# Graph-convolution layer followed by a top-two mixture-of-experts feed-forward layer

A Trainium2 kernel in raw Bass, and a series of changes to it. Each change is traced through the code, then its result is given.

The vector engine turns edge endpoints into one-hot rows in a ring inside `zbig`, and the tensor engine sums their products into an adjacency-count matrix that the scalar engine copies out and that is then transposed into `CT`. Two normalized aggregations with a Relu layer between them follow, then a group normalization, a residual and a layer norm whose rows go to `xn_rows`. Gate scores pick two experts per token, and ranks and block tables give each choice a slot in blocks of 224. A loop over the blocks gathers token rows, runs the gated expert network and stores results to `y_rows`, from which the last loop gathers and combines two rows per token. Large buffers are reused under several views, and explicit semaphores between the five engine programs order every reuse.

## The inputs

The reference program's inputs, by name, type and shape:

~~~text
x: float32 [1250, 512]
src: int32 [21250]
dst: int32 [21250]
L0_gnn_W1: float32 [512, 2048]
L0_gnn_b1: float32 [2048]
L0_gnn_W2: float32 [2048, 512]
L0_gnn_b2: float32 [512]
L0_ffn_wg: float32 [512, 16]
L0_ffn_w0: float32 [16, 512, 1024]
L0_ffn_w1: float32 [16, 512, 1024]
L0_ffn_wo: float32 [16, 1024, 512]
~~~

## The kernel

This version passes the check below.

~~~python
from contextlib import ExitStack
import concourse.bass as bass
from concourse import mybir
F32 = mybir.dt.float32
F16 = mybir.dt.float16
I32 = mybir.dt.int32
ALU = mybir.AluOpType
ACT = mybir.ActivationFunctionType
AX_X = mybir.AxisListType.X
P = 128
GROUP = 64
LN_EPS = 1e-5
NORM_EPS = 1e-12
SLOTS = 224
SB = SLOTS - P
NO_NODE = 1300
RING = 4
Y_RING = 3
def gnn_moe_kernel(nc, x, src, dst, W1, b1, W2, b2, wg, w0, w1, wo, out):
    N, D = x.shape
    H = W1.shape[1]
    NE = src.shape[0]
    X, _, M = w0.shape
    NT = -(-N // P)
    NP = NT * P
    LAST = N - (NT - 1) * P
    KT, HT, MT = D // P, H // P, M // P
    G = D // GROUP
    ET = -(-NE // P)
    EB = ET - P
    EFULL = NE // P - P
    EREST = NE - (NE // P) * P
    EC = ET + NT
    BMAX = (2 * N + X * SLOTS) // SLOTS
    NIDX = BMAX + 1
    BPE = -(-N // SLOTS)
    NCH = [(0, 512), (512, 512), (1024, NP - 1024)]
    CCH = [(0, 512), (512, 512), (1024, N - 1024)]
    ZC = 256
    assert NT == 10 and KT == 4 and MT == 8 and 0 < EB <= P and NE > 3 * P
    xn_rows = nc.dram_tensor("xn_rows", [N, D], F32).ap()
    slot_token = nc.dram_tensor("slot_token", [NIDX * SLOTS, 1], I32).ap()
    y_rows = nc.dram_tensor("y_rows", [BMAX * SLOTS, D], F32).ap()
    with ExitStack() as ctx:
        def sb(name, shape, dt=F32):
            return ctx.enter_context(nc.sbuf_tensor(name, shape, dt))
        def sem(name):
            return ctx.enter_context(nc.semaphore(name))
        xt = sb("xt", [P, NT, D])
        xs = sb("xs", [P, NT, D])
        CT = sb("CT", [P, NT, NP])
        aggn = sb("aggn", [P, KT, NP])
        w1big = sb("w1big", [P, KT, H])
        w2big = sb("w2big", [P, HT, D])
        zbig = sb("zbig", [P, HT, ZC])
        xn2 = aggn[:, :, :].rearrange("p k n -> p (k n)").rearrange("p (t d) -> p t d", d=D)
        onehot = zbig[:, :, :].rearrange("p h z -> p (h z)").bitcast(F16)
        OHW = 1408
        assert RING * OHW <= HT * ZC * 2 and N + P <= OHW
        w0s = w1big[:, :, 0:M]
        w1s = w1big[:, :, M:2 * M]
        wos = zbig[:, :, :].rearrange("p h z -> p (h z)").rearrange("p (j d) -> p j d", d=D)
        w2flat = w2big[:, :, :].rearrange("p h d -> p (h d)")
        crow = aggn[:, 0:2, :]
        xT = w2flat[:, 0:KT * SLOTS].rearrange("p (k s) -> p k s", k=KT)
        hT = w2flat[:, 1024:1024 + MT * SLOTS].rearrange("p (m s) -> p m s", m=MT)
        sil = w2flat[:, 3072:3072 + 2 * SLOTS].rearrange("p (m s) -> p m s", m=2)
        grow = w2flat[:, 4096:5120].rearrange("p (a d) -> p a d", a=2)
        ysb = w2flat[:, 5120:6144].rearrange("p (a d) -> p a d", a=2)
        ctflat = CT[:, :, :].rearrange("p k n -> p (k n)")
        zflat = zbig[:, :, :].rearrange("p h z -> p (h z)")
        erow = ctflat[:, 0:4 * P].bitcast(I32).rearrange("p (q e) -> p q e", q=4)
        erowf = ctflat[:, 4 * P:8 * P].rearrange("p (q e) -> p q e", q=4)
        jidx = ctflat[:, 1024:1536].rearrange("p (q j) -> p q j", q=2)
        jval = ctflat[:, 1536:2048].rearrange("p (q j) -> p q j", q=2)
        diag = zflat[:, 0:NP]
        zero_row = zflat[:, 3072:3072 + D]
        assert RING * OHW <= 2 * 3072
        scratch = w2flat[:, 0:5 * D].rearrange("p (a d) -> p a d", a=5)
        xnT = scratch[:, 4, :]
        LW = NT * X
        gate = ctflat[:, 4096:4096 + 12 * LW].rearrange("p (j l) -> p j l", j=12)
        btab = ctflat[0:1, 6144:6144 + 32 * X].rearrange("p (b e) -> p b e", b=32)
        ygath = CT[:, 0:Y_RING, 0:2 * D].rearrange("p r (k d) -> p r k d", k=2)
        iota_n = sb("iota_n", [P, NP], F16)
        ident = sb("ident", [P, P])
        ones = sb("ones", [P, P])
        upper = sb("upper", [P, P])
        ecol = sb("ecol", [P, 2, EC])
        spans = sb("spans", [P, 2, 2])
        rel = sb("rel", [P, 4, NT])
        tlo = sb("tlo", [P, 2, NT])
        span_c = sb("span_c", [P, 4])
        run_table = sb("run_table", [1, 3, 16], I32)
        mv = sb("mv", [P, NT, 2])
        st6 = sb("st6", [P, NT, 6])
        deg = sb("deg", [P, NT])
        small = sb("small", [P, 12, NT])
        dinv = sb("dinv", [P, NT])
        scl = sb("scl", [P, NT])
        dinv_row = sb("dinv_row", [P, NP])
        b1c = sb("b1c", [P, HT])
        b2b = sb("b2b", [P, D])
        wgs = sb("wgs", [P, KT, X])
        nsm = sb("nsm", [P, 8, G])
        c16 = sb("c16", [P, LW])
        valid = sb("valid", [P, NT])
        tok = sb("tok", [P, NT], I32)
        rt = sb("rt", [P, 10, X])
        slotf = sb("slotf", [P, 2, NT])
        sloti = sb("sloti", [P, 2, NT], I32)
        tops = sb("tops", [P, 8, NT])
        bidx = sb("bidx", [1, 32])
        block_expert = sb("block_expert", [1, 34], I32)
        bef = sb("bef", [1, 34])
        zeros_i = sb("zeros_i", [P, 64], I32)
        idx_all = sb("idx_all", [P, 2, NIDX], I32)
        held = sb("held", [P, 2])
        idx_now = sb("idx_now", [P, 2], I32)
        ps = ctx.enter_context(nc.psum_tensor("ps", [P, 8, 512], F32))
        consts = sem("consts")
        zero_set = sem("zero_set")
        y_zeroed = sem("y_zeroed")
        edge_pad, x_pad, crow_pad = sem("edge_pad"), sem("x_pad"), sem("crow_pad")
        ld_edge, ld_x, ld_w1, ld_w2, ld_small = (sem(n) for n in ("ld_edge", "ld_x", "ld_w1", "ld_w2", "ld_small"))
        dve = sem("dve")
        edge_rows = sem("edge_rows")
        edge_cols_t = sem("edge_cols_t")
        rel_ready = sem("rel_ready")
        rel_t = sem("rel_t")
        span_ready = sem("span_ready")
        table_t = sem("table_t")
        table_ready = sem("table_ready")
        oh_ready = sem("oh_ready")
        oh_free = sem("oh_free")
        c_built = sem("c_built")
        c_row = sem("c_row")
        c_trans = sem("c_trans")
        ct_done = sem("ct_done")
        root_in = sem("root_in")
        root_out = sem("root_out")
        diag_ready = sem("diag_ready")
        bcast_ready = sem("bcast_ready")
        xs_ready = sem("xs_ready")
        agg_ps = sem("agg_ps")
        agg_done = sem("agg_done")
        z_ps = sem("z_ps")
        z_done = sem("z_done")
        y_ps = sem("y_ps")
        y_done = sem("y_done")
        o_ps = sem("o_ps")
        o_read = sem("o_read")
        sq_out = sem("sq_out")
        xn_done = sem("xn_done")
        xnT_ps = sem("xnT_ps")
        xnT_done = sem("xnT_done")
        gate_ps = sem("gate_ps")
        st_xn = sem("st_xn")
        exp_in = sem("exp_in")
        exp_out = sem("exp_out")
        routes = sem("routes")
        rank_ps = sem("rank_ps")
        slots_ready = sem("slots_ready")
        blocks_ready = sem("blocks_ready")
        list_zero = sem("list_zero")
        list_done = sem("list_done")
        idx_loaded = sem("idx_loaded")
        idx_ready = sem("idx_ready")
        gath_a, gath_b = sem("gath_a"), sem("gath_b")
        g_trans = sem("g_trans")
        xT_done = sem("xT_done")
        ld_w = [sem(f"ld_wp{i}") for i in range(6)]
        wo_used = sem("wo_used")
        gu_ps = sem("gu_ps")
        silu_done = sem("silu_done")
        h_done = sem("h_done")
        yb_ps = sem("yb_ps")
        yb_done = sem("yb_done")
        st_ya, st_yb = sem("st_ya"), sem("st_yb")
        ygat = [sem(f"ygat{i}") for i in range(Y_RING)]
        comb = sem("comb")
        st_out = sem("st_out")
        w_pieces = [
            (w0s[:, :, 0:M // 2], lambda e: w0[bass.ds(e, 1), :, 0:M // 2].rearrange("o (k p) m -> p (o k) m", p=P)),
            (w1s[:, :, 0:M // 2], lambda e: w1[bass.ds(e, 1), :, 0:M // 2].rearrange("o (k p) m -> p (o k) m", p=P)),
            (w0s[:, :, M // 2:M], lambda e: w0[bass.ds(e, 1), :, M // 2:M].rearrange("o (k p) m -> p (o k) m", p=P)),
            (w1s[:, :, M // 2:M], lambda e: w1[bass.ds(e, 1), :, M // 2:M].rearrange("o (k p) m -> p (o k) m", p=P)),
            (wos[:, 0:MT // 2, :], lambda e: wo[bass.ds(e, 1), 0:M // 2, :].rearrange("o (j p) d -> p (o j) d", p=P)),
            (wos[:, MT // 2:MT, :], lambda e: wo[bass.ds(e, 1), M // 2:M, :].rearrange("o (j p) d -> p (o j) d", p=P)),
        ]
        block = ctx.enter_context(nc.Block())
        @block.sync
        def _(sp):
            sp.wait_ge(edge_pad, 1)
            for q, e in ((2, dst), (0, src)):
                sp.dma_start(erow[:, q, :], e[0:P * P].rearrange("(j p) -> j p", p=P)).then_inc(ld_edge, 16)
                sp.dma_start(erow[0:EFULL, q + 1, :],
                             e[P * P:(P + EFULL) * P].rearrange("(j p) -> j p", p=P)).then_inc(ld_edge, 16)
                if EREST:
                    sp.dma_start(erow[EFULL:EFULL + 1, q + 1, 0:EREST],
                                 e[(P + EFULL) * P:NE].rearrange("(a p) -> a p", a=1)).then_inc(ld_edge, 16)
            sp.wait_ge(x_pad, 1)
            sp.dma_start(xt[:, 0:NT - 1, :], x[0:(NT - 1) * P, :].rearrange("(t p) d -> p t d", p=P)).then_inc(ld_x, 16)
            sp.dma_start(xt[0:LAST, NT - 1, :], x[(NT - 1) * P:N, :]).then_inc(ld_x, 16)
            sp.dma_start(b1c[:, :], b1.rearrange("(h p) -> p h", p=P), allow_slow_non_contiguous=True).then_inc(ld_small, 16)
            sp.dma_start(b2b[:, :], b2.rearrange("(a d) -> a d", a=1).broadcast_to([P, D])).then_inc(ld_small, 16)
            sp.dma_start(wgs[:, :, :], wg.rearrange("(k p) e -> p k e", p=P)).then_inc(ld_small, 16)
            sp.dma_start(w1big[:, :, :], W1.rearrange("(k p) h -> p k h", p=P)).then_inc(ld_w1, 16)
            sp.dma_start(w2big[:, :, :], W2.rearrange("(h p) d -> p h d", p=P)).then_inc(ld_w2, 16)
            sp.wait_ge(zero_set, 1)
            sp.dma_start(y_rows[X * SLOTS:BMAX * SLOTS, :].rearrange("(p j) d -> p j d", p=SLOTS // 2),
                         zero_row[0:SLOTS // 2, :].unsqueeze(1).broadcast_to([SLOTS // 2, 2 * (BMAX - X), D])).then_inc(y_zeroed, 16)
            sp.wait_ge(y_ps, NT)
            for i, (where, what) in enumerate(w_pieces):
                sp.dma_start(where, what(0)).then_inc(ld_w[i], 16)
            for t in range(NT):
                sp.wait_ge(xn_done, t + 1)
                n = P if t < NT - 1 else LAST
                sp.dma_start(xn_rows[t * P:t * P + n, :], xn2[0:n, t, :]).then_inc(st_xn, 16)
            sp.wait_ge(blocks_ready, 1)
            n_blocks = sp.value_load(block_expert[0:1, 33:34], min_val=2, max_val=BMAX)
            with sp.Fori(0, n_blocks - 1) as b:
                e = sp.value_load(block_expert[0:1, bass.ds(b + 1, 1)], min_val=0, max_val=X - 1)
                for i, (where, what) in enumerate(w_pieces):
                    if i == 0:
                        sp.wait_ge(gu_ps, b * MT + MT // 2)
                    if i == 2:
                        sp.wait_ge(gu_ps, b * MT + MT)
                    if i == 4:
                        sp.wait_ge(wo_used, b + 1)
                    if i == 5:
                        sp.wait_ge(yb_ps, b + 1)
                    sp.dma_start(where, what(e)).then_inc(ld_w[i], 16)
            for t in range(NT):
                sp.wait_ge(comb, t + 1)
                n = P if t < NT - 1 else LAST
                sp.dma_start(out[t * P:t * P + n, :], xt[0:n, t, :]).then_inc(st_out, 16)
            sp.wait_ge(st_out, 16 * NT)
        @block.gpsimd
        def _(pool):
            g = nc.gpsimd
            g.memset(erow[:, :, :], NO_NODE).then_inc(edge_pad, 1)
            g.iota(iota_n[:, :], pattern=[[1, NP]], base=0, channel_multiplier=0,
                   allow_small_or_imprecise_dtypes=True).then_inc(consts, 1)
            g.memset(ident[:, :], 0.0).then_inc(consts, 1)
            g.memset(ones[:, :], 1.0).then_inc(consts, 1)
            g.memset(upper[:, :], 1.0).then_inc(consts, 1)
            g.memset(valid[:, :], 1.0).then_inc(consts, 1)
            pool.wait_ge(consts, 5)
            g.affine_select(out=ident[:, :], in_=ident[:, :], compare_op=ALU.not_equal, fill=1.0, base=0,
                            pattern=[[-1, P]], channel_multiplier=1).then_inc(consts, 1)
            g.affine_select(out=upper[:, :], in_=upper[:, :], compare_op=ALU.is_ge, fill=0.0, base=-1,
                            pattern=[[1, P]], channel_multiplier=-1).then_inc(consts, 1)
            g.affine_select(out=valid[:, :], in_=valid[:, :], compare_op=ALU.is_ge, fill=0.0, base=N - 1,
                            pattern=[[-P, NT]], channel_multiplier=-1).then_inc(consts, 1)
            for q in range(2):
                g.iota(ecol[:, q, ET:EC], pattern=[[P, NT]], base=0, channel_multiplier=1,
                       allow_small_or_imprecise_dtypes=True).then_inc(consts, 1)
                g.iota(tlo[:, q, :], pattern=[[P, NT]], base=q * (P - 1), channel_multiplier=0,
                       allow_small_or_imprecise_dtypes=True).then_inc(consts, 1)
                g.iota(jidx[:, q, :], pattern=[[1 - 2 * q, 256]], base=1 if q == 0 else 256, channel_multiplier=0,
                       allow_small_or_imprecise_dtypes=True).then_inc(consts, 1)
            pool.wait_ge(consts, 14)
            for q in range(2):
                g.affine_select(out=ecol[:, q, ET:EC], in_=ecol[:, q, ET:EC], compare_op=ALU.is_ge,
                                fill=float(NO_NODE), base=N - 1, pattern=[[-P, NT]],
                                channel_multiplier=-1).then_inc(consts, 1)
            g.iota(tok[:, :], pattern=[[P, NT]], base=0, channel_multiplier=1).then_inc(consts, 1)
            g.iota(c16[:, :], pattern=[[0, NT], [-1, X]], base=X, channel_multiplier=0,
                   allow_small_or_imprecise_dtypes=True).then_inc(consts, 1)
            g.iota(bidx[:, :], pattern=[[1, 32]], base=0, channel_multiplier=0,
                   allow_small_or_imprecise_dtypes=True).then_inc(consts, 1)
            g.memset(zeros_i[:, :], 0).then_inc(consts, 1)
            pool.wait_ge(consts, 20)
            def hold(c):
                g.tensor_tensor(held[:, c:c + 1], ones[:, 0:1], ones[:, 0:1], ALU.mult)
            g.dma_start(slot_token.rearrange("(p j) a -> p (j a)", p=SLOTS // 2), zeros_i[0:SLOTS // 2, 0:2 * NIDX]).then_inc(list_zero, 16)
            pool.wait_ge(list_zero, 16)
            pool.wait_ge(slots_ready, 1)
            for t in range(NT):
                n = P if t < NT - 1 else LAST
                for k in range(2):
                    g.indirect_dma_start(out=slot_token, out_offset=bass.IndirectOffsetOnAxis(ap=sloti[0:n, k, t:t + 1], axis=0),
                                         in_=tok[0:n, t:t + 1], in_offset=None).then_inc(list_done, 16)
            pool.wait_ge(list_done, 16 * 2 * NT)
            by_slot = slot_token.rearrange("(b s) a -> s (b a)", s=SLOTS)
            g.dma_start(idx_all[:, 0, :], by_slot[0:P, :], allow_slow_non_contiguous=True).then_inc(idx_loaded, 16)
            g.dma_start(idx_all[0:SB, 1, :], by_slot[P:SLOTS, :], allow_slow_non_contiguous=True).then_inc(idx_loaded, 16)
            pool.wait_ge(idx_loaded, 32)
            pool.wait_ge(st_xn, 16 * NT)
            pool.wait_ge(blocks_ready, 1)
            n_blocks = pool.value_load(block_expert[0:1, 33:34], min_val=2, max_val=BMAX)
            with pool.Fori(0, n_blocks + 1) as b:
                pool.wait_ge(g_trans, b)
                g.tensor_copy(idx_now[:, 0:1], idx_all[:, 0, bass.ds(b, 1)]).then_inc(idx_ready, 1)
                g.tensor_copy(idx_now[0:SB, 1:2], idx_all[0:SB, 1, bass.ds(b, 1)]).then_inc(idx_ready, 1)
                pool.wait_ge(idx_ready, b * 2 + 2)
                hold(0)
                g.indirect_dma_start(out=grow[:, 0, :], out_offset=None, in_=xn_rows,
                                     in_offset=bass.IndirectOffsetOnAxis(ap=idx_now[:, 0:1], axis=0)).then_inc(gath_a, 16)
                g.indirect_dma_start(out=grow[0:SB, 1, :], out_offset=None, in_=xn_rows,
                                     in_offset=bass.IndirectOffsetOnAxis(ap=idx_now[0:SB, 1:2], axis=0)).then_inc(gath_b, 16)
            pool.wait_ge(st_ya, n_blocks * 16)
            pool.wait_ge(st_yb, n_blocks * 16)
            hold(1)
            for t in range(NT):
                n = P if t < NT - 1 else LAST
                if t >= Y_RING:
                    pool.wait_ge(comb, t - Y_RING + 1)
                for k in range(2):
                    g.indirect_dma_start(out=ygath[0:n, t % Y_RING, k, :], out_offset=None, in_=y_rows,
                                         in_offset=bass.IndirectOffsetOnAxis(ap=sloti[0:n, k, t:t + 1], axis=0)
                                         ).then_inc(ygat[t % Y_RING], 16)
        @block.scalar
        def _(act):
            s = nc.scalar
            def root(n, where):
                act.wait_ge(root_in, n)
                s.activation(where, where, ACT.Sqrt).then_inc(root_out, 1)
            def c_tile(t, par):
                act.wait_ge(c_built, t + 1)
                if not isinstance(t, int) or t >= 2:
                    act.wait_ge(c_trans, t * 3 - 3)
                s.activation(crow[:, par, 0:N], ps[:, 3 * par:3 * par + 3, :].rearrange("p a n -> p (a n)")[:, 0:N],
                             ACT.Copy, accum_out=deg[:, bass.ds(t, 1)]).then_inc(c_row, 1)
            def c_cols(t):
                for q, n in enumerate((4, 4, 2)):
                    act.wait_ge(c_trans, t * 3 + q + 1)
                    s.activation(CT[:, 4 * q:4 * q + n, bass.ds(t * P, P)],
                                 ps[:, 6 + q % 2, 0:n * P].rearrange("p (a n) -> p a n", a=n), ACT.Copy).then_inc(ct_done, 1)
            act.wait_ge(crow_pad, 1)
            c_tile(0, 0)
            c_tile(1, 1)
            c_cols(0)
            with act.Fori(0, NT // 2 - 1) as i:
                c_tile(i * 2 + 2, 0)
                c_cols(i * 2 + 1)
                c_tile(i * 2 + 3, 1)
                c_cols(i * 2 + 2)
            c_cols(NT - 1)
            root(1, small[:, 0, :])
            root(2, small[:, 4, :])
            act.wait_ge(ld_small, 48)
            act.wait_ge(y_zeroed, 16)
            n = 0
            for c in range(NP // ZC):
                for h in range(HT):
                    act.wait_ge(z_ps, n + 1)
                    s.activation(zbig[:, h, :], ps[:, n % 4, 0:ZC], ACT.Relu, bias=b1c[:, h:h + 1]).then_inc(z_done, 1)
                    n += 1
            for t in range(NT):
                act.wait_ge(o_read, t + 1)
                s.activation(scratch[:, 2 + t % 2, :], scratch[:, t % 2, :], ACT.Square).then_inc(sq_out, 1)
                root(3 + 2 * t, nsm[:, 1, :])
                root(4 + 2 * t, small[:, 8, t:t + 1])
            act.wait_ge(exp_in, 1)
            s.activation(tops[:, 3, :], tops[:, 2, :], ACT.Exp).then_inc(exp_out, 1)
            act.wait_ge(blocks_ready, 1)
            n_blocks = act.value_load(block_expert[0:1, 33:34], min_val=2, max_val=BMAX)
            def take_xT(b):
                act.wait_ge(g_trans, b + 1)
                s.activation(xT[:, :, 0:P], ps[:, 0, :].rearrange("p (k n) -> p k n", k=KT), ACT.Copy).then_inc(xT_done, 1)
            take_xT(0)
            with act.Fori(0, n_blocks) as b:
                for m in range(MT):
                    act.wait_ge(gu_ps, b * MT + m + 1)
                    s.activation(sil[:, m % 2, :], ps[:, 2 + m % 2, 0:SLOTS], ACT.Silu).then_inc(silu_done, 1)
                take_xT(b + 1)
                act.wait_ge(yb_ps, b + 1)
                act.wait_ge(st_ya, b * 16)
                s.activation(ysb[:, 0, :], ps[:, 6, :], ACT.Copy).then_inc(yb_done, 1)
                act.wait_ge(yb_done, b * 2 + 2)
                act.dma_start(y_rows[bass.ds(b * SLOTS, P), :], ysb[:, 0, :]).then_inc(st_ya, 16)
                act.dma_start(y_rows[bass.ds(b * SLOTS + P, SB), :], ysb[0:SB, 1, :]).then_inc(st_yb, 16)
        @block.vector
        def _(v):
            V = nc.vector
            steps = [0]
            def then(ins):
                steps[0] += 1
                ins.then_inc(dve, 1)
                v.wait_ge(dve, steps[0])
            roots = [0]
            def rsqrt(rows, value):
                V.tensor_copy(rows[0], value).then_inc(root_in, 1)
                roots[0] += 1
                v.wait_ge(root_out, roots[0])
                then(V.reciprocal(rows[2], rows[0]))
                newton(rows, value)
            def newton(rows, value):
                then(V.tensor_tensor(rows[1], rows[2], rows[2], ALU.mult))
                then(V.tensor_tensor(rows[3], rows[1], value, ALU.mult))
                then(V.tensor_scalar(rows[1], rows[3], -0.5, 1.5, ALU.mult, ALU.add))
                then(V.tensor_tensor(rows[0], rows[2], rows[1], ALU.mult))
            V.memset(xt[:, NT - 1, :], 0.0).then_inc(x_pad, 1)
            V.memset(crow[:, 0, N:NP], 0.0)
            V.memset(crow[:, 1, N:NP], 0.0).then_inc(crow_pad, 1)
            V.memset(zero_row, 0.0).then_inc(zero_set, 1)
            V.memset(st6[:, :, :], 0.0).then_inc(h_done, 2)
            V.memset(run_table[0:1, :, :], 0).then_inc(oh_free, RING - 1)
            v.wait_ge(ld_edge, 16 * (6 if EREST else 4))
            V.tensor_copy(erowf, erow[:, :, :]).then_inc(edge_rows, 1)
            v.wait_ge(edge_rows, 1)
            for q in range(2):
                V.tensor_reduce(spans[:, 0, q:q + 1], erowf[:, 2 + q, :], AX_X, ALU.min)
                then(V.tensor_reduce(spans[:, 1, q:q + 1], erowf[:, 2 + q, :], AX_X, ALU.max))
            v.wait_ge(consts, 20)
            for q in range(2):
                V.tensor_scalar(rel[:, q, :], tlo[:, 1, :], spans[:, 0, q:q + 1], None, ALU.is_ge)
                then(V.tensor_scalar(rel[:, 2 + q, :], tlo[:, 0, :], spans[:, 1, q:q + 1], None, ALU.is_le))
            V.tensor_tensor(rel[:, 0:2, :], rel[:, 0:2, :], rel[:, 2:4, :], ALU.mult).then_inc(rel_ready, 1)
            v.wait_ge(edge_cols_t, 1)
            V.tensor_copy(ecol[:, 0, 0:ET], ps[:, 0, 0:ET])
            then(V.tensor_copy(ecol[:, 1, 0:ET], ps[:, 0, 2 * P:2 * P + ET]))
            v.wait_ge(rel_t, 1)
            for q in range(2):
                then(V.tensor_tensor(jval[0:NT, q, 0:ET], ps[0:NT, 1, 0:ET], jidx[0:NT, q, 0:ET], ALU.mult))
                then(V.tensor_reduce(span_c[0:NT, q:q + 1], jval[0:NT, q, 0:ET], AX_X, ALU.max))
            then(V.tensor_scalar(span_c[0:NT, 1:2], span_c[0:NT, 1:2], -1.0, 256.0, ALU.mult, ALU.add))
            then(V.tensor_scalar(span_c[0:NT, 1:2], span_c[0:NT, 1:2], float(ET - 2), None, ALU.min))
            then(V.tensor_scalar(span_c[0:NT, 2:3], span_c[0:NT, 1:2], 2.0, None, ALU.add))
            then(V.tensor_tensor(span_c[0:NT, 0:1], span_c[0:NT, 0:1], span_c[0:NT, 2:3], ALU.max))
            V.tensor_tensor(span_c[0:NT, 2:3], span_c[0:NT, 0:1], span_c[0:NT, 1:2], ALU.subtract).then_inc(span_ready, 1)
            v.wait_ge(table_t, 1)
            V.tensor_copy(run_table[0:1, :, 0:NT], ps[0:1, 1, 0:48].rearrange("p (a n) -> p a n", a=3)[:, :, 0:NT]).then_inc(table_ready, 1)
            v.wait_ge(table_ready, 1)
            def one_hots(col, n, t):
                v.wait_ge(oh_free, n + 1)
                g = n + t
                dst_lo = t * P
                o = g % RING * OHW
                V.tensor_scalar(onehot[:, bass.ds(o, N)], iota_n[:, 0:N], ecol[:, 0, bass.ds(col, 1)], None, ALU.is_equal)
                V.tensor_scalar(onehot[:, bass.ds(o + N, P)], iota_n[:, bass.ds(dst_lo, P)],
                                ecol[:, 1, bass.ds(col, 1)], None, ALU.is_equal).then_inc(oh_ready, 1)
            with v.Fori(0, NT) as t:
                first = v.value_load(run_table[0:1, 0, bass.ds(t, 1)], min_val=0, max_val=ET - 2)
                count = v.value_load(run_table[0:1, 1, bass.ds(t, 1)], min_val=2, max_val=ET)
                base = v.value_load(run_table[0:1, 2, bass.ds(t, 1)], min_val=0, max_val=(NT - 1) * ET)
                with v.Fori(0, count) as i:
                    one_hots(nc.s_assert_within(first + i, 0, ET - 1, skip_runtime_bounds_check_because="a run ends at ET or before"), base + i, t)
                one_hots(t + ET, base + count, t)
            v.wait_ge(ld_x, 32)
            for t in range(NT):
                last = V.bn_stats(st6[:, t, :], xt[:, t, :])
            then(last)
            for t in range(NT):
                last = V.bn_aggr(mv[:, t, :], st6[:, t, :])
            then(last)
            then(V.tensor_scalar(small[:, 10, :], mv[:, :, 1], LN_EPS, None, ALU.add))
            rsqrt([small[:, j, :] for j in range(4)], small[:, 10, :])
            v.wait_ge(c_row, NT)
            then(V.tensor_scalar(small[:, 9, :], deg[:, :], 1.0, None, ALU.max))
            rsqrt([small[:, j, :] for j in range(4, 8)], small[:, 9, :])
            then(V.tensor_copy(dinv[:, :], small[:, 4, :]))
            then(V.tensor_tensor(scl[:, :], dinv[:, :], small[:, 0, :], ALU.mult))
            for t in range(NT):
                V.tensor_scalar(xs[:, t, :], xt[:, t, :], mv[:, t, 0:1], scl[:, t:t + 1], ALU.subtract,
                                ALU.mult).then_inc(xs_ready, 1)
            for t in range(NT):
                V.tensor_scalar(diag[:, t * P:(t + 1) * P], ident[:, :], dinv[:, t:t + 1], None,
                                ALU.mult).then_inc(diag_ready, 1)
            v.wait_ge(bcast_ready, 1)
            then(V.tensor_copy(dinv_row[:, :], ps[:, 0:3, :].rearrange("p a n -> p (a n)")[:, 0:NP]))
            n = 0
            for m in range(KT):
                for lo, w in NCH:
                    v.wait_ge(agg_ps, n + 1)
                    V.tensor_tensor(aggn[:, m, lo:lo + w], ps[:, 3 + n % 4, 0:w], dinv_row[:, lo:lo + w],
                                    ALU.mult).then_inc(agg_done, 1)
                    n += 1
            for t in range(NT):
                v.wait_ge(y_ps, t + 1)
                V.tensor_scalar(xs[:, t, :], ps[:, 4 + t % 2, :], dinv[:, t:t + 1], None, ALU.mult).then_inc(y_done, 1)
            v.wait_ge(ld_small, 48)
            for t in range(NT):
                z, sq = scratch[:, t % 2, :], scratch[:, 2 + t % 2, :]
                v.wait_ge(o_ps, t + 1)
                V.scalar_tensor_tensor(z, ps[:, t % 3, :], dinv[:, t:t + 1], b2b[:, :], ALU.mult, ALU.add).then_inc(o_read, 1)
                v.wait_ge(sq_out, t + 1)
                then(V.tensor_reduce(nsm[:, 0, :], sq.rearrange("p (g f) -> p g f", g=G), AX_X, ALU.add))
                V.tensor_copy(nsm[:, 1, :], nsm[:, 0, :]).then_inc(root_in, 1)
                roots[0] += 1
                v.wait_ge(root_out, roots[0])
                then(V.tensor_scalar(nsm[:, 1, :], nsm[:, 1, :], NORM_EPS, None, ALU.max))
                then(V.reciprocal(nsm[:, 3, :], nsm[:, 1, :]))
                newton([nsm[:, 5, :], nsm[:, 2, :], nsm[:, 3, :], nsm[:, 4, :]], nsm[:, 0, :])
                then(V.tensor_scalar(nsm[:, 5, :], nsm[:, 5, :], 1.0 / NORM_EPS, None, ALU.min))
                then(V.tensor_tensor(z.rearrange("p (g f) -> p g f", g=G), z.rearrange("p (g f) -> p g f", g=G),
                                     nsm[:, 5, :].unsqueeze(2).broadcast_to([P, G, GROUP]), ALU.mult))
                then(V.tensor_tensor(xt[:, t, :], xt[:, t, :], z, ALU.add))
                then(V.bn_stats(st6[:, t, :], xt[:, t, :]))
                then(V.bn_aggr(mv[:, t, :], st6[:, t, :]))
                then(V.tensor_scalar(small[:, 10, t:t + 1], mv[:, t, 1:2], LN_EPS, None, ALU.add))
                rsqrt([small[:, j, t:t + 1] for j in (8, 1, 2, 3)], small[:, 10, t:t + 1])
                V.tensor_scalar(xn2[:, t, :], xt[:, t, :], mv[:, t, 0:1], small[:, 8, t:t + 1], ALU.subtract,
                                ALU.mult).then_inc(xn_done, 1)
                v.wait_ge(xnT_ps, t + 1)
                V.tensor_copy(xnT, ps[:, 3 + t % 2, :]).then_inc(xnT_done, 1)
            v.wait_ge(gate_ps, NT)
            g3 = lambda j: gate[:, j, :].rearrange("p (t e) -> p t e", e=X)
            c3 = c16[:, :].rearrange("p (t e) -> p t e", e=X)
            over = lambda ap: ap.unsqueeze(2).broadcast_to([P, NT, X])
            then(V.tensor_copy(gate[:, 0, :], ps[:, 5, 0:LW]))
            for k in range(2):
                then(V.tensor_reduce(tops[:, k, :], g3(k), AX_X, ALU.max))
                then(V.tensor_tensor(g3(2), g3(k), over(tops[:, k, :]), ALU.is_equal))
                then(V.tensor_tensor(g3(3), g3(2), c3, ALU.mult))
                then(V.tensor_reduce(tops[:, 7, :], g3(3), AX_X, ALU.max))
                then(V.tensor_tensor(g3(4 + k), c3, over(tops[:, 7, :]), ALU.is_equal))
                if k == 0:
                    then(V.scalar_tensor_tensor(gate[:, 1, :], gate[:, 4, :], -3.0e38, gate[:, 0, :], ALU.mult, ALU.add))
            V.tensor_tensor(tops[:, 2, :], tops[:, 1, :], tops[:, 0, :], ALU.subtract).then_inc(exp_in, 1)
            then(V.tensor_tensor(gate[:, 6, :], gate[:, 4, :], gate[:, 5, :], ALU.add))
            V.tensor_tensor(g3(7), g3(6), over(valid[:, :]), ALU.mult).then_inc(routes, 1)
            v.wait_ge(exp_out, 1)
            then(V.tensor_scalar(tops[:, 4, :], tops[:, 3, :], 1.0, None, ALU.add))
            then(V.reciprocal(tops[:, 5, :], tops[:, 4, :]))
            then(V.tensor_tensor(tops[:, 6, :], tops[:, 5, :], tops[:, 3, :], ALU.mult))
            v.wait_ge(rank_ps, 1)
            then(V.tensor_copy(gate[:, 8, :], ps[:, 7, 0:LW]))
            then(V.memset(rt[:, 0, :], 0.0))
            for t in range(NT):
                then(V.tensor_tensor(gate[:, 9, t * X:(t + 1) * X], ps[:, 6, t * X:(t + 1) * X], rt[:, t % 2, :], ALU.add))
                then(V.tensor_tensor(rt[:, (t + 1) % 2, :], ps[:, 7, t * X:(t + 1) * X], rt[:, t % 2, :], ALU.add))
            tot = rt[:, NT % 2, :]
            then(V.memset(rt[:, 2, :], 1.0))
            for m in range(1, BPE):
                then(V.tensor_scalar(rt[:, 3, :], tot, float(m * SLOTS), None, ALU.is_gt))
                then(V.tensor_tensor(rt[:, 2, :], rt[:, 2, :], rt[:, 3, :], ALU.add))
            cur, nxt, sh = 4, 5, 1
            then(V.tensor_copy(rt[:, cur, :], rt[:, 2, :]))
            while sh < X:
                V.tensor_copy(rt[:, nxt, 0:sh], rt[:, cur, 0:sh])
                then(V.tensor_tensor(rt[:, nxt, sh:X], rt[:, cur, sh:X], rt[:, cur, 0:X - sh], ALU.add))
                cur, nxt, sh = nxt, cur, 2 * sh
            ends = rt[:, cur, :]
            then(V.tensor_tensor(rt[:, 6, :], ends, rt[:, 2, :], ALU.subtract))
            then(V.tensor_scalar(rt[:, 7, :], rt[:, 6, :], float(SLOTS), None, ALU.mult))
            then(V.tensor_tensor(g3(10), g3(9), rt[:, 7, :].unsqueeze(1).broadcast_to([P, NT, X]), ALU.add))
            for k in range(2):
                then(V.tensor_tensor(g3(11), g3(10), g3(4 + k), ALU.mult))
                then(V.tensor_reduce(slotf[:, k, :], g3(11), AX_X, ALU.add))
            V.tensor_copy(sloti[:, :, :], slotf[:, :, :]).then_inc(slots_ready, 1)
            bt = btab
            then(V.tensor_tensor(bt, bidx[0:1, :].unsqueeze(2).broadcast_to([1, 32, X]),
                                 ends[0:1, :].unsqueeze(1).broadcast_to([1, 32, X]), ALU.is_ge))
            then(V.tensor_reduce(bef[0:1, 0:32], bt, AX_X, ALU.add))
            then(V.tensor_scalar(bef[0:1, 0:32], bef[0:1, 0:32], float(X - 1), None, ALU.min))
            then(V.tensor_copy(bef[0:1, 32:33], ends[0:1, X - 1:X]))
            then(V.tensor_copy(bef[0:1, 33:34], ends[0:1, X - 1:X]))
            V.tensor_copy(block_expert[0:1, :], bef[0:1, :]).then_inc(blocks_ready, 1)
            v.wait_ge(blocks_ready, 1)
            n_blocks = v.value_load(block_expert[0:1, 33:34], min_val=2, max_val=BMAX)
            def take_xT(b):
                v.wait_ge(g_trans, b + 1)
                V.tensor_copy(xT[:, :, P:SLOTS], ps[:, 1, 0:KT * SB].rearrange("p (k n) -> p k n", k=KT)).then_inc(xT_done, 1)
            take_xT(0)
            with v.Fori(0, n_blocks) as b:
                for m in range(MT):
                    v.wait_ge(silu_done, b * MT + m + 1)
                    V.tensor_tensor(hT[:, m, :], ps[:, 4 + m % 2, 0:SLOTS], sil[:, m % 2, :], ALU.mult).then_inc(h_done, 1)
                take_xT(b + 1)
                v.wait_ge(yb_ps, b + 1)
                v.wait_ge(st_yb, b * 16)
                V.tensor_copy(ysb[0:SB, 1, :], ps[0:SB, 7, :]).then_inc(yb_done, 1)
            for t in range(NT):
                n = P if t < NT - 1 else LAST
                v.wait_ge(ygat[t % Y_RING], 32 * (t // Y_RING + 1))
                then(V.scalar_tensor_tensor(xt[0:n, t, :], ygath[0:n, t % Y_RING, 0, :], tops[0:n, 5, t:t + 1],
                                            xt[0:n, t, :], ALU.mult, ALU.add))
                V.scalar_tensor_tensor(xt[0:n, t, :], ygath[0:n, t % Y_RING, 1, :], tops[0:n, 6, t:t + 1],
                                       xt[0:n, t, :], ALU.mult, ALU.add).then_inc(comb, 1)
        @block.tensor
        def _(pe):
            T = nc.tensor
            pe.wait_ge(consts, 20)
            pe.wait_ge(edge_rows, 1)
            for q in range(4):
                last = T.transpose(ps[:, 0, q * P:(q + 1) * P], erowf[:, q, :], ident[:, :])
            last.then_inc(edge_cols_t, 1)
            pe.wait_ge(rel_ready, 1)
            T.transpose(ps[0:NT, 1, 0:P], rel[:, 0, :], ident[:, :])
            T.transpose(ps[0:NT, 1, P:P + EB], rel[0:EB, 1, :], ident[0:EB, 0:EB]).then_inc(rel_t, 1)
            pe.wait_ge(span_ready, 1)
            for j, (c, rhs) in enumerate(((1, ident), (2, ident), (2, upper))):
                last = T.matmul(ps[0:1, 1, 16 * j:16 * j + NT], span_c[0:NT, c:c + 1], rhs[0:NT, 0:NT],
                                start=True, stop=True)
            last.then_inc(table_t, 1)
            pe.wait_ge(table_ready, 1)
            def count_edges(par, g, start, stop):
                pe.wait_ge(oh_ready, g + 1)
                o = g % RING * OHW
                for q, (lo, w) in enumerate(CCH):
                    last = T.matmul(ps[:, 3 * par + q, 0:w], onehot[:, bass.ds(o + N, P)],
                                    onehot[:, bass.ds(o + lo, w)], start=start, stop=stop)
                last.then_inc(c_built if stop else oh_free, 1)
            def build(t, par):
                count = pe.value_load(run_table[0:1, 1, bass.ds(t, 1)], min_val=2, max_val=ET)
                base = pe.value_load(run_table[0:1, 2, bass.ds(t, 1)], min_val=0, max_val=(NT - 1) * ET)
                if not isinstance(t, int) or t >= 2:
                    pe.wait_ge(c_row, t - 1)
                count_edges(par, base + t, True, False)
                with pe.Fori(1, count) as i:
                    count_edges(par, base + t + i, False, False)
                count_edges(par, base + t + count, False, True)
            def turn(t, par):
                pe.wait_ge(c_row, t + 1)
                for q, n in enumerate((4, 4, 2)):
                    pe.wait_ge(ct_done, t * 3 + max(q - 1, 0))
                    for a in range(n):
                        k = 4 * q + a
                        last = T.transpose(ps[:, 6 + q % 2, a * P:(a + 1) * P], crow[:, par, k * P:(k + 1) * P], ident[:, :])
                    last.then_inc(c_trans, 1)
            build(0, 0)
            with pe.Fori(0, NT // 2 - 1) as i:
                build(i * 2 + 1, 1)
                turn(i * 2, 0)
                build(i * 2 + 2, 0)
                turn(i * 2 + 1, 1)
            build(NT - 1, 1)
            turn(NT - 2, 0)
            turn(NT - 1, 1)
            pe.wait_ge(diag_ready, NT)
            for q, (lo, w) in enumerate(NCH):
                last = T.matmul(ps[:, q, 0:w], ones[:, :], diag[:, lo:lo + w], start=True, stop=True)
            last.then_inc(bcast_ready, 1)
            pe.wait_ge(ct_done, 3 * NT)
            pe.wait_ge(xs_ready, NT)
            n = 0
            for m in range(KT):
                for lo, w in NCH:
                    if n >= 4:
                        pe.wait_ge(agg_done, n - 3)
                    for k in range(NT):
                        last = T.matmul(ps[:, 3 + n % 4, 0:w], xs[:, k, m * P:(m + 1) * P], CT[:, k, lo:lo + w],
                                        start=k == 0, stop=k == NT - 1)
                    last.then_inc(agg_ps, 1)
                    n += 1
            pe.wait_ge(ld_w1, 16)
            pe.wait_ge(ld_w2, 16)
            pe.wait_ge(agg_done, n)
            n = 0
            for c in range(NP // ZC):
                for h in range(HT):
                    if n >= 4:
                        pe.wait_ge(z_done, n - 3)
                    for k in range(KT):
                        last = T.matmul(ps[:, n % 4, 0:ZC], w1big[:, k, h * P:(h + 1) * P],
                                        aggn[:, k, c * ZC:(c + 1) * ZC], start=k == 0, stop=k == KT - 1)
                    last.then_inc(z_ps, 1)
                    n += 1
                pe.wait_ge(z_done, n)
                for a in range(ZC // P):
                    t = c * (ZC // P) + a
                    if t >= 2:
                        pe.wait_ge(y_done, t - 1)
                    for h in range(HT):
                        last = T.matmul(ps[:, 4 + t % 2, :], zbig[:, h, a * P:(a + 1) * P], w2big[:, h, :],
                                        start=h == 0, stop=h == HT - 1)
                    last.then_inc(y_ps, 1)
            def gate_tile(t):
                pe.wait_ge(xn_done, t + 1)
                if t >= 1:
                    pe.wait_ge(xnT_done, t)
                for k in range(KT):
                    last = T.transpose(ps[:, 3 + t % 2, k * P:(k + 1) * P], xn2[:, t, k * P:(k + 1) * P], ident[:, :])
                last.then_inc(xnT_ps, 1)
                pe.wait_ge(xnT_done, t + 1)
                for k in range(KT):
                    last = T.matmul(ps[:, 5, t * X:(t + 1) * X], xnT[:, k * P:(k + 1) * P], wgs[:, k, :],
                                    start=k == 0, stop=k == KT - 1)
                last.then_inc(gate_ps, 1)
            pe.wait_ge(y_done, NT)
            pe.wait_ge(ld_small, 48)
            for t in range(NT):
                if t >= 3:
                    pe.wait_ge(o_read, t - 2)
                for k in range(NT):
                    last = T.matmul(ps[:, t % 3, :], CT[:, k, t * P:(t + 1) * P], xs[:, k, :],
                                    start=k == 0, stop=k == NT - 1)
                last.then_inc(o_ps, 1)
                if t >= 1:
                    gate_tile(t - 1)
            gate_tile(NT - 1)
            pe.wait_ge(routes, 1)
            T.matmul(ps[:, 6, 0:LW], upper[:, :], gate[:, 7, :], start=True, stop=True)
            T.matmul(ps[:, 7, 0:LW], ones[:, :], gate[:, 7, :], start=True, stop=True).then_inc(rank_ps, 1)
            def turn_rows(b):
                pe.wait_ge(gath_a, b * 16 + 16)
                pe.wait_ge(gath_b, b * 16 + 16)
                for k in range(KT):
                    T.transpose(ps[:, 0, k * P:(k + 1) * P], grow[:, 0, k * P:(k + 1) * P], ident[:, :])
                for k in range(KT):
                    last = T.transpose(ps[:, 1, k * SB:(k + 1) * SB], grow[0:SB, 1, k * P:(k + 1) * P], ident[0:SB, 0:SB])
                last.then_inc(g_trans, 1)
            pe.wait_ge(blocks_ready, 1)
            n_blocks = pe.value_load(block_expert[0:1, 33:34], min_val=2, max_val=BMAX)
            turn_rows(0)
            with pe.Fori(0, n_blocks) as b:
                pe.wait_ge(xT_done, b * 2 + 2)
                for m in range(MT):
                    if m % (MT // 2) == 0:
                        for i in range(2):
                            pe.wait_ge(ld_w[2 * (m // (MT // 2)) + i], b * 16 + 16)
                    pe.wait_ge(h_done, b * MT + m + 1)
                    for ws, bank in ((w0s, 2), (w1s, 4)):
                        for k in range(KT):
                            last = T.matmul(ps[:, bank + m % 2, 0:SLOTS], ws[:, k, m * P:(m + 1) * P], xT[:, k, :],
                                            start=k == 0, stop=k == KT - 1)
                    last.then_inc(gu_ps, 1)
                turn_rows(b + 1)
                pe.wait_ge(h_done, b * MT + MT + 2)
                pe.wait_ge(yb_done, b * 2)
                for m in range(MT):
                    if m % (MT // 2) == 0:
                        pe.wait_ge(ld_w[4 + m // (MT // 2)], b * 16 + 16)
                    T.matmul(ps[:, 6, :], hT[:, m, 0:P], wos[:, m, :], start=m == 0, stop=m == MT - 1)
                    last = T.matmul(ps[0:SB, 7, :], hT[:, m, P:SLOTS], wos[:, m, :], start=m == 0, stop=m == MT - 1)
                    if m == MT // 2 - 1:
                        last.then_inc(wo_used, 1)
                last.then_inc(yb_ps, 1)
INPUTS = ["x", "src", "dst", "L0_gnn_W1", "L0_gnn_b1", "L0_gnn_W2", "L0_gnn_b2",
          "L0_ffn_wg", "L0_ffn_w0", "L0_ffn_w1", "L0_ffn_wo"]
def kernel(**inputs):
    import numpy as np
    import concourse.bacc as bacc
    from concourse.bass_utils import run_bass_kernel_spmd
    nc = bacc.Bacc("TRN2", target_bir_lowering=False, num_devices=1)
    arrays, args = {}, []
    for name in INPUTS:
        a = np.ascontiguousarray(inputs[name])
        arrays[f"in_{name}"] = a
        args.append(nc.dram_tensor(f"in_{name}", a.shape, mybir.dt.from_np(a.dtype), kind="ExternalInput").ap())
    out = nc.dram_tensor("out", arrays["in_x"].shape, F32, kind="ExternalOutput").ap()
    gnn_moe_kernel(nc, *args, out)
    result = run_bass_kernel_spmd(nc, [arrays], core_ids=[0])
    return result.results[0]["out"]
~~~

## The check

Each version is built for the chip and then run in the instruction-level simulator with its race detector on. The run must end, and the outputs must be finite and agree with the reference within bounds. A version can fail by a data race (a PSUM bank conflict among them), a semaphore race, a deadlock, NaN or inf, wrong values, a read of memory that it has not written, or a refusal by the build. The simulator fills memory that was never written with NaN and refuses most reads of bytes that still belong to an earlier tile.

## Change 1, to the kernel above

~~~diff
--- before.py
+++ after.py
@@ -74,8 +74,6 @@
         jidx = ctflat[:, 1024:1536].rearrange("p (q j) -> p q j", q=2)
         jval = ctflat[:, 1536:2048].rearrange("p (q j) -> p q j", q=2)
         diag = zflat[:, 0:NP]
-        zero_row = zflat[:, 3072:3072 + D]
-        assert RING * OHW <= 2 * 3072
         scratch = w2flat[:, 0:5 * D].rearrange("p (a d) -> p a d", a=5)
         xnT = scratch[:, 4, :]
         LW = NT * X
@@ -115,12 +113,10 @@
         bef = sb("bef", [1, 34])
         zeros_i = sb("zeros_i", [P, 64], I32)
         idx_all = sb("idx_all", [P, 2, NIDX], I32)
-        held = sb("held", [P, 2])
+        held = sb("held", [P, 1])
         idx_now = sb("idx_now", [P, 2], I32)
         ps = ctx.enter_context(nc.psum_tensor("ps", [P, 8, 512], F32))
         consts = sem("consts")
-        zero_set = sem("zero_set")
-        y_zeroed = sem("y_zeroed")
         edge_pad, x_pad, crow_pad = sem("edge_pad"), sem("x_pad"), sem("crow_pad")
         ld_edge, ld_x, ld_w1, ld_w2, ld_small = (sem(n) for n in ("ld_edge", "ld_x", "ld_w1", "ld_w2", "ld_small"))
         dve = sem("dve")
@@ -207,9 +203,6 @@
             sp.dma_start(wgs[:, :, :], wg.rearrange("(k p) e -> p k e", p=P)).then_inc(ld_small, 16)
             sp.dma_start(w1big[:, :, :], W1.rearrange("(k p) h -> p k h", p=P)).then_inc(ld_w1, 16)
             sp.dma_start(w2big[:, :, :], W2.rearrange("(h p) d -> p h d", p=P)).then_inc(ld_w2, 16)
-            sp.wait_ge(zero_set, 1)
-            sp.dma_start(y_rows[X * SLOTS:BMAX * SLOTS, :].rearrange("(p j) d -> p j d", p=SLOTS // 2),
-                         zero_row[0:SLOTS // 2, :].unsqueeze(1).broadcast_to([SLOTS // 2, 2 * (BMAX - X), D])).then_inc(y_zeroed, 16)
             sp.wait_ge(y_ps, NT)
             for i, (where, what) in enumerate(w_pieces):
                 sp.dma_start(where, what(0)).then_inc(ld_w[i], 16)
@@ -272,8 +265,8 @@
                    allow_small_or_imprecise_dtypes=True).then_inc(consts, 1)
             g.memset(zeros_i[:, :], 0).then_inc(consts, 1)
             pool.wait_ge(consts, 20)
-            def hold(c):
-                g.tensor_tensor(held[:, c:c + 1], ones[:, 0:1], ones[:, 0:1], ALU.mult)
+            def hold():
+                g.tensor_tensor(held[:, :], ones[:, 0:1], ones[:, 0:1], ALU.mult)
             g.dma_start(slot_token.rearrange("(p j) a -> p (j a)", p=SLOTS // 2), zeros_i[0:SLOTS // 2, 0:2 * NIDX]).then_inc(list_zero, 16)
             pool.wait_ge(list_zero, 16)
             pool.wait_ge(slots_ready, 1)
@@ -295,14 +288,14 @@
                 g.tensor_copy(idx_now[:, 0:1], idx_all[:, 0, bass.ds(b, 1)]).then_inc(idx_ready, 1)
                 g.tensor_copy(idx_now[0:SB, 1:2], idx_all[0:SB, 1, bass.ds(b, 1)]).then_inc(idx_ready, 1)
                 pool.wait_ge(idx_ready, b * 2 + 2)
-                hold(0)
+                hold()
                 g.indirect_dma_start(out=grow[:, 0, :], out_offset=None, in_=xn_rows,
                                      in_offset=bass.IndirectOffsetOnAxis(ap=idx_now[:, 0:1], axis=0)).then_inc(gath_a, 16)
                 g.indirect_dma_start(out=grow[0:SB, 1, :], out_offset=None, in_=xn_rows,
                                      in_offset=bass.IndirectOffsetOnAxis(ap=idx_now[0:SB, 1:2], axis=0)).then_inc(gath_b, 16)
             pool.wait_ge(st_ya, n_blocks * 16)
             pool.wait_ge(st_yb, n_blocks * 16)
-            hold(1)
+            hold()
             for t in range(NT):
                 n = P if t < NT - 1 else LAST
                 if t >= Y_RING:
@@ -341,7 +334,6 @@
             root(1, small[:, 0, :])
             root(2, small[:, 4, :])
             act.wait_ge(ld_small, 48)
-            act.wait_ge(y_zeroed, 16)
             n = 0
             for c in range(NP // ZC):
                 for h in range(HT):
@@ -395,7 +387,6 @@
             V.memset(xt[:, NT - 1, :], 0.0).then_inc(x_pad, 1)
             V.memset(crow[:, 0, N:NP], 0.0)
             V.memset(crow[:, 1, N:NP], 0.0).then_inc(crow_pad, 1)
-            V.memset(zero_row, 0.0).then_inc(zero_set, 1)
             V.memset(st6[:, :, :], 0.0).then_inc(h_done, 2)
             V.memset(run_table[0:1, :, :], 0).then_inc(oh_free, RING - 1)
             v.wait_ge(ld_edge, 16 * (6 if EREST else 4))
~~~

This change removes `zero_row`, its memset, the zero fill of the tail of `y_rows`, and the semaphores `zero_set` and `y_zeroed`, and it narrows `held` to one column that both calls of `hold()` write. Two things are to be checked: whether every `y_rows` row gathered into `ygath` is stored by an expert block beforehand, and whether successive writes of `held` are ordered on the Pool queue.

`rt[:, 2, :]` starts at 1.0 and gains 1 for each `m * SLOTS` that an expert's total exceeds, and the running sum `ends` finishes at `n_blocks`. A token's slot is its expert's first block times 224 plus an exclusive rank, so it lies below `n_blocks * 224`. The scalar engine stores 128 and 96 rows for every block, and Pool waits for `n_blocks * 16` on `st_ya` and `st_yb` before gathering. Every gathered row has been stored.

`hold()` carries no increment. Inside the loop, each trip's `pool.wait_ge(idx_ready, b * 2 + 2)` covers two copies queued behind the previous trip's hold, and each Q7 core works in order, so that hold is covered.

Behind the last trip's hold stand only two gathers. Their issue follows a wait on copies in front of the hold, so `st_ya` and `st_yb`, which descend from those gathers, certify Pool only up to those copies. The next `hold()` rewrites the same column of `held` unordered: a data race. A chip would come to no harm, since each core writes 1.0 twice in order.

Verdict: it fails with a data race.

Result: the version failed with a data race.

~~~text
RaceCondition: Single-core race (core 0)
WRITE(held) without proper synchronization with prior op WRITE(held) which is Pool instruction #132, but this WRITE is only synchronized with Pool instructions through #131.
Prior Instruction I-310 :  PL TensorTensor wait:S[idx_ready]>=R[Pool_tmp_307] out=[dt.float32@held_set:[[1, 128], [1, 1]]] in=[dt.float32@ones_set:[[128, 128], [1, 1]], dt.float32@ones_set:[[128, 128], [1, 1]]] op=AluOpType.mult 
Current Instruction I-325 :  PL TensorTensor wait:S[st_yb]>=R[Pool_tmp_321] out=[dt.float32@held_set:[[1, 128], [1, 1]]] in=[dt.float32@ones_set:[[128, 128], [1, 1]], dt.float32@ones_set:[[128, 128], [1, 1]]] op=AluOpType.mult 
~~~

## Change 2, to the kernel above

~~~diff
--- before.py
+++ after.py
@@ -119,8 +119,6 @@
         idx_now = sb("idx_now", [P, 2], I32)
         ps = ctx.enter_context(nc.psum_tensor("ps", [P, 8, 512], F32))
         consts = sem("consts")
-        zero_set = sem("zero_set")
-        y_zeroed = sem("y_zeroed")
         edge_pad, x_pad, crow_pad = sem("edge_pad"), sem("x_pad"), sem("crow_pad")
         ld_edge, ld_x, ld_w1, ld_w2, ld_small = (sem(n) for n in ("ld_edge", "ld_x", "ld_w1", "ld_w2", "ld_small"))
         dve = sem("dve")
@@ -207,9 +205,6 @@
             sp.dma_start(wgs[:, :, :], wg.rearrange("(k p) e -> p k e", p=P)).then_inc(ld_small, 16)
             sp.dma_start(w1big[:, :, :], W1.rearrange("(k p) h -> p k h", p=P)).then_inc(ld_w1, 16)
             sp.dma_start(w2big[:, :, :], W2.rearrange("(h p) d -> p h d", p=P)).then_inc(ld_w2, 16)
-            sp.wait_ge(zero_set, 1)
-            sp.dma_start(y_rows[X * SLOTS:BMAX * SLOTS, :].rearrange("(p j) d -> p j d", p=SLOTS // 2),
-                         zero_row[0:SLOTS // 2, :].unsqueeze(1).broadcast_to([SLOTS // 2, 2 * (BMAX - X), D])).then_inc(y_zeroed, 16)
             sp.wait_ge(y_ps, NT)
             for i, (where, what) in enumerate(w_pieces):
                 sp.dma_start(where, what(0)).then_inc(ld_w[i], 16)
@@ -341,7 +336,6 @@
             root(1, small[:, 0, :])
             root(2, small[:, 4, :])
             act.wait_ge(ld_small, 48)
-            act.wait_ge(y_zeroed, 16)
             n = 0
             for c in range(NP // ZC):
                 for h in range(HT):
@@ -395,7 +389,6 @@
             V.memset(xt[:, NT - 1, :], 0.0).then_inc(x_pad, 1)
             V.memset(crow[:, 0, N:NP], 0.0)
             V.memset(crow[:, 1, N:NP], 0.0).then_inc(crow_pad, 1)
-            V.memset(zero_row, 0.0).then_inc(zero_set, 1)
             V.memset(st6[:, :, :], 0.0).then_inc(h_done, 2)
             V.memset(run_table[0:1, :, :], 0).then_inc(oh_free, RING - 1)
             v.wait_ge(ld_edge, 16 * (6 if EREST else 4))
~~~

This change removes the memset of `zero_row`, the DMA that zeroes the tail of `y_rows`, the semaphores `zero_set` and `y_zeroed`, and their waits. Two things are to be checked: whether the Relu writes into `zbig` remain ordered after every earlier access to those bytes through `onehot` and `diag`, and whether each `y_rows` row that `sloti` selects is written before the gather into `ygath`.

Each Relu into `zbig[:, h, :]` first passes `act.wait_ge(z_ps, n + 1)`. The tensor engine posts `z_ps` on matmuls that follow, in its program, every `count_edges` read of `onehot` and the broadcast that reads `diag`; the Trainium skill's TensorE page states that matmuls complete in program order. The vector engine's writes come earlier still: each ring slot is read after `pe.wait_ge(oh_ready, g + 1)`, and `diag` after `pe.wait_ge(diag_ready, NT)` with one increment per tile. Columns 3072 to 3583, the `zero_row` view, have lost both their memset and their DMA reader. The first Relu is ordered after all earlier accesses.

An expert receives one block plus one for each multiple of 224 that its total exceeds, and its ranks are exclusive, so every slot lies below `n_blocks * SLOTS`. The scalar engine's `n_blocks` trips each store rows `b * SLOTS` onward, 128 plus 96, which tiles that range completely. Pool waits for `n_blocks * 16` on both store semaphores before the first gather into `ygath`. Rows beyond that range stay unwritten and unselected.

Verdict: it passes the check.

Result: the version passed the check.

## Change 3, to the kernel above

~~~diff
--- before.py
+++ after.py
@@ -341,7 +341,6 @@
             root(1, small[:, 0, :])
             root(2, small[:, 4, :])
             act.wait_ge(ld_small, 48)
-            act.wait_ge(y_zeroed, 16)
             n = 0
             for c in range(NP // ZC):
                 for h in range(HT):
~~~

This change removes the scalar engine's wait on `y_zeroed` before the Relu loop that fills `zbig`, and keeps the zero fill of `y_rows` itself. Two things are to be checked: whether the fill's writes to `y_rows` are complete before later stores and gathers touch those rows, and whether the DMA has finished reading `zero_row` before the Relu activations write the same bytes of `zbig`.

The fill writes `y_rows` from row `X * SLOTS` on and reports on `y_zeroed`, whose single wait stood in the scalar program. That engine also issues the `y_rows` stores, so a block with index `X` or above now stores into filled rows with no wait on the fill. Those stores come in the expert loop, long after the Relu loop.

`zero_row` is columns 3072 to 3583 of `zflat`. `zbig[:, h, :]` starts at column `h * 256`, so in the first chunk h = 12 writes 3072 to 3327 and h = 13 writes 3328 to 3583. These activations wait on `z_ps`, which follows `ld_w1`, `ld_w2` and the aggregation; `ld_small` was waited on before the loop.

All three loads are issued on the sync queue before the fill, so their completion says nothing about it. Before the Relu loop, only `y_zeroed` reports that the fill has finished reading its source. The Relu for h = 12 is therefore unordered against that read and can replace zeros still being copied: a data race on `zbig`.

Verdict: it fails with a data race.

Result: the version failed with a data race.

~~~text
RaceCondition: Single-core race (core 0)
WRITE(zbig) without proper synchronization with prior op READ(zbig) that updates y_zeroed to 16, but this WRITE only waited on y_zeroed >= 0. The prior op is SDMA packets on HWDGE queue of SP (qSPDynamicHW) engines 0,1,2,3,4,5,6,7,8,9,10,11,12,13,14,15 (#13 on engine 0).
Prior Instruction I-68 :  SP DMACopy wait:S[zero_set]>=1 out=[dt.float32@y_rows_set+1835008:[[512, 2464], [1, 1], [1, 512]]] in=[dt.float32@zbig_set+3072:[[4096, 112], [0, 22], [1, 512]]] queue=qSPDynamicHW mode=Copy oob_is_err=True cce_op=AluOpType.bypass single_packet=False ant_dge_precooked=False  update:S[y_zeroed]+=16
[cut]
~~~
